# A change to a kernel

A Trainium2 kernel in raw Bass. Each change is traced through the code before it is run; then its result is given, and at the end why.

## The inputs

The reference program's inputs, by name, type and shape:

~~~text
x: float32 [8, 128, 256]
ctx_2048: float32 [8, 128, 256]
g_xattn: float32 [1]
g_ffn: float32 [1]
L0_ffn_wg_router: float32 [32, 256]
L0_ffn_w_gate: float32 [32, 256, 176]
L0_ffn_w_up: float32 [32, 256, 176]
L0_ffn_w_down: float32 [32, 176, 256]
L0_ffn_ws_gate: float32 [256, 352]
L0_ffn_ws_up: float32 [256, 352]
L0_ffn_ws_down: float32 [352, 256]
~~~

## The kernel

This version passes the check below. Parts that the changes do not touch are left out, as marked.

~~~python
import concourse.bass as bass
# ... lines 2 to 7 stand in the diff
ALU = mybir.AluOpType
ACT = mybir.ActivationFunctionType
AX = mybir.AxisListType
P = 128
B, T = 8, 256
NH, DH = 8, 16
PAIRS = 4
KC = 2
E, F, TOPK = 32, 176, 6
FH = F // 2
FS = 2 * F
FS_CHUNKS = [(0, 128), (128, 128), (256, 96)]
TOKENS = B * P
# ... lines 21 to 34 stand in the diff
    acc_dram = [nc.dram_tensor(f"acc{i}", (TOKENS + P, T), F32, kind="Internal").ap() for i in range(TILES)]
    with ExitStack() as ctx:
        def sb(name, shape, dt=F32):
# ... lines 38 to 50 stand in the diff
        tg = sb("tg", [P, 2])
# ... lines 52 to 64 stand in the diff
        rden = sb("rden", [P, 2, T])
        att = sb("att", [P, 2, T])
        x2 = sb("x2", [P, B, T])
        st1, mv1 = sb("st1", [P, B, 6]), sb("mv1", [P, B, 2])
        st2, mv2 = sb("st2", [P, B, 6]), sb("mv2", [P, B, 2])
        ve1, rstd1 = sb("ve1", [P, B]), sb("rstd1", [P, B])
        ve2, rstd2 = sb("ve2", [P, B]), sb("rstd2", [P, B])
        rows = sb("rows", [P, B, ROW])
        zT = sb("zT", [P, B, KC, P])
        m8, negm, esum, rsum = sb("m8", [P, B, 8]), sb("negm", [P, B]), sb("esum", [P, B]), sb("rsum", [P, B])
        ex, score = sb("ex", [P, B, E]), sb("score", [P, B, E])
        v8, idx8, idxf = sb("v8", [P, B, 8]), sb("idx8", [P, B, 8], U32), sb("idxf", [P, B, TOPK])
        onehot = sb("onehot", [P, 2, TOPK, E])
        chosen = sb("chosen", [P, B, E], BF16)
        before = sb("before", [P, B + 1, E], BF16)
        wsum, wrec, wgate = sb("wsum", [P, B]), sb("wrec", [P, B]), sb("wgate", [P, B])
        posk, over = sb("posk", [P, B, TOPK]), sb("over", [P, B, TOPK])
        prod = sb("prod", [P, 2, TOPK, E])
        dest_f = sb("dest_f", [P, B, TOPK])
        dest = sb("dest", [P, B, TOPK], U32)
        row0 = sb("row0", [P, ROW])
        cmax = sb("cmax", [P, 1])
# ... lines 87 to 107 stand in the diff
        s_cst, s_gate, s_wr, s_wsh = sem("consts_loaded"), sem("gates_loaded"), sem("router_loaded"), sem("shared_loaded")
        s_tg, s_setup, s_pconst, s_row0, s_wrps, s_wrT = (sem("tanh_gates"), sem("setup_dve"), sem("setup_pool"),
# ... lines 110 to 117 stand in the diff
        s_st2, s_mv2, s_ve2, s_rstd2, s_z = sem("ln2_stats"), sem("ln2_mv"), sem("ln2_eps"), sem("ln2_rstd"), sem("z_ready")
        s_zps, s_zT, s_lg = sem("z_turned"), sem("zT_ready"), sem("logits")
        s_m8, s_negm, s_ex, s_rsum, s_score = sem("max8"), sem("neg_max"), sem("exp_logits"), sem("rsum"), sem("router_score")
        s_v8, s_idx, s_idxf, s_oh, s_ch = sem("top8"), sem("top_idx"), sem("top_idx_f"), sem("onehot"), sem("chosen")
        s_wsum, s_weps, s_wrec, s_wg, s_w = sem("wsum"), sem("wsum_eps"), sem("wrec"), sem("wgate"), sem("row_weights")
        s_bef, s_pos, s_prod, s_posk = sem("before"), sem("positions"), sem("pos_prod"), sem("pos_k")
        s_over, s_d1, s_dest, s_scat = sem("over_cap"), sem("dest_raw"), sem("dest"), sem("scattered")
        s_cnt, s_cmax, s_flag = sem("counts"), sem("count_max"), sem("flag")
        s_shps, s_sg_s, s_h_s, s_hps_s, s_hT_s, s_y_s, s_base = (
            sem("sh_gu"), sem("sh_silu"), sem("sh_h"), sem("sh_hturned"), sem("sh_hT"), sem("sh_down"), sem("sh_base"))
        s_seed = [sem(f"sh_seeded{i}") for i in range(2)]
        s_w_in = [sem(f"expert_w_loaded{r}") for r in range(RING)]
        s_x_in = [sem(f"slots_loaded{r}") for r in range(RING)]
        s_xps, s_xT, s_wcol = sem("slots_turned"), sem("slots_T"), sem("slot_weights")
        s_gu = [sem(f"gate_up{t}") for t in range(TILES)]
        s_sg = [sem(f"silu{t}") for t in range(TILES)]
        s_h = [sem(f"hidden{t}") for t in range(TILES)]
        s_hps = [sem(f"hidden_turned{t}") for t in range(TILES)]
        s_hT = [sem(f"hidden_T{t}") for t in range(TILES)]
        s_y = [sem(f"down{t}") for t in range(TILES)]
        s_ys = [sem(f"y_scaled{t}") for t in range(TILES)]
        s_acc = [sem(f"acc_added{t}") for t in range(TILES)]
        s_go = sem("adds_begun")
        o_in, o_xps, o_xT, o_wcol, o_gu, o_sg, o_h, o_hps, o_hT, o_y, o_ys, o_acc = (
            sem("ov_in"), sem("ov_turned"), sem("ov_T"), sem("ov_wcol"), sem("ov_gu"), sem("ov_silu"), sem("ov_h"),
# ... lines 143 to 148 stand in the diff
            if isinstance(e, int):
                return v[e, :, first:first + tiles, :]
# ... lines 151 to 156 left out
        def load_weights(eng, e, r, done):
            eng.dma_start(wgu[:, r, :, 0:F], of_expert(w_gate, e, "e (c p) f -> e p c f", p=P)).then_inc(done, 16)
            eng.dma_start(wgu[:, r, :, F:2 * F], of_expert(w_up, e, "e (c p) f -> e p c f", p=P)).then_inc(done, 16)
            eng.dma_start(wd[:, r, :, :], of_expert(w_down, e, "e (c p) n -> e p c n", p=FH)).then_inc(done, 16)
        def experts(eng, body):
            body(0, 0)
            groups = (E - 1) // RING
            with eng.Fori(0, groups) as i:
                for j in range(RING):
                    body(i * RING + (j + 1), (j + 1) % RING)
            for e in range(1 + groups * RING, E):
                body(e, e % RING)
        @block.sync
# ... lines 170 to 182 stand in the diff
            sp.dma_start(acc_dram[0][TOKENS:TOKENS + P, :], row0[:, 0:T]).then_inc(s_acc0, 16)
            sp.dma_start(acc_dram[1].rearrange("(n p) r -> p n r", p=P),
                         row0[:, 0:T].unsqueeze(1).to_broadcast([P, B + 1, T])).then_inc(s_acc0, 16)
            sp.dma_start(wsg[:, :, :], ws_gate.rearrange("(c p) f -> p c f", p=P)).then_inc(s_wsh, 16)
            sp.dma_start(wsu[:, :, :], ws_up.rearrange("(c p) f -> p c f", p=P)).then_inc(s_wsh, 16)
            for c, (f0, n) in enumerate(FS_CHUNKS):
                sp.dma_start(wsd[0:n, c, :], ws_down[f0:f0 + n, :]).then_inc(s_wsh, 16)
            for e in range(RING):
                load_weights(sp, e, e, s_w_in[e])
            for b in range(B):
                sp.wait_ge(s_base, b + 1)
                sp.dma_start(acc_dram[0][b * P:(b + 1) * P, :], base[:, b % 2, :]).then_inc(s_seed[b % 2], 16)
# ... lines 195 to 198 left out
            with sp.Fori(0, E // RING - 1) as i:
                for r in range(RING):
                    for t in range(TILES):
                        sp.wait_ge(s_acc[t], i * (16 * RING) + 16 * (r + 1))
                    load_weights(sp, i * RING + (r + RING), r, s_w_in[r])
                    sp.dma_start(slot[:, r, :, :], slot_rows(i * RING + (r + RING), TILES)).then_inc(s_x_in[r], 16)
            for t in range(TILES):
                sp.wait_ge(s_acc[t], 16 * E)
            sp.wait_ge(s_flag, 1)
            n_max = sp.value_load(flag[0:1, 0:1], min_val=0, max_val=TOKENS)
            with sp.If(n_max > TILES * P):
                with sp.Fori(0, E) as e:
                    sp.wait_ge(o_free, e + 1)
# ... lines 212 to 218 stand in the diff
                    sp.dma_start(fin[:, (c * 2 + t) * half * T:(c * 2 + t + 1) * half * T].rearrange("p (n r) -> p n r", r=T),
                                 acc_dram[t][c * half * P:(c + 1) * half * P, :].rearrange("(n p) r -> p n r", p=P)
                                 ).then_inc(s_fin_in, 16)
            for c in range(2):
                sp.wait_ge(s_fin, c + 1)
                sp.dma_start(out[c * half:(c + 1) * half].rearrange("n p r -> p n r"),
                             fin[:, c * 2 * half * T:(c * 2 + 1) * half * T].rearrange("p (n r) -> p n r", r=T)
                             ).then_inc(s_out, 16)
            sp.wait_ge(s_out, 32)
            sp.wait_ge(s_acc0, 32)
            sp.wait_ge(s_init, 16)
        @block.tensor
        def _(pe):
# ... lines 232 to 261 stand in the diff
                    pe.wait_ge(s_p, PAIRS * (b + 1))
                    pe.wait_ge(s_vm, 2 * (b + 1))
# ... lines 264 to 276 stand in the diff
                pe.wait_ge(s_z, b + 1)
                pe.wait_ge(s_vm, 2 * min(b + 4, B))
                if b >= 1:
                    pe.wait_ge(s_zT, b)
                for c in range(KC):
                    last = pe.transpose(t_ps[:, c, :], rows[:, b, c * P:(c + 1) * P], ident)
# ... lines 283 to 289 stand in the diff
                for c in range(KC):
                    last = pe.matmul(logit_ps, zT[:, b, c, :], wrT[:, c, :], start=c == 0, stop=c == KC - 1)
                last.then_inc(s_lg, 1)
# ... lines 293 to 326 stand in the diff
                if b >= 2:
                    pe.wait_ge(s_h_s, b - 1)
                for k, w in enumerate((wsg, wsu)):
                    for c in range(KC):
                        last = pe.matmul(score_ps[:, b % 2, k, 0:FS], zT[:, b, c, :], w[:, c, :],
                                         start=c == 0, stop=c == KC - 1)
                last.then_inc(s_shps, 1)
            def sh_turn(b):
# ... lines 335 to 337 left out
                for c, (f0, n) in enumerate(FS_CHUNKS):
                    last = pe.transpose(bank[4 + b % 2][0:n, c * P:(c + 1) * P], hs[:, b % 2, f0:f0 + n], ident)
                last.then_inc(s_hps_s, 1)
            def sh_down(b):
# ... lines 342 to 344 left out
                for c, (f0, n) in enumerate(FS_CHUNKS):
                    last = pe.matmul(bank[6][:, 0:T], hsT[0:n, b % 2, c, :], wsd[0:n, c, :], start=c == 0, stop=c == 2)
# ... lines 347 to 363 left out
            def turn_slots(e, r, par):
                pe.wait_ge(s_x_in[r], e // RING * 16 + 16 if isinstance(e, int) else (e - r) * (16 // RING) + 16)
                if not (isinstance(e, int) and e < 2):
                    pe.wait_ge(s_xT, e - 1)
                for t in range(TILES):
                    for c in range(KC):
                        k = t * KC + c
                        last = pe.transpose(bank[par][:, k * P:(k + 1) * P], slot[:, r, t, c * P:(c + 1) * P], ident)
                last.then_inc(s_xps, 1)
            def gate_up(e, r, par, t):
                if t == 0:
                    pe.wait_ge(s_w_in[r], e // RING * 48 + 48 if isinstance(e, int) else (e - r) * (48 // RING) + 48)
                    pe.wait_ge(s_xT, e + 1)
# ... lines 377 to 383 stand in the diff
                pe.wait_ge(s_h[t], e + 1)
                if not (isinstance(e, int) and e == 0):
                    pe.wait_ge(s_hT[t], e)
                for c in range(2):
                    last = pe.transpose(bank[4 + t][0:FH, c * P:(c + 1) * P], h[:, t, c * FH:(c + 1) * FH], ident)
                last.then_inc(s_hps[t], 1)
            def down(e, r, t):
# ... lines 391 to 393 left out
                for c in range(2):
                    last = pe.matmul(bank[6 + t][:, 0:T], hT[:, t, c, :], wd[:, r, c, :], start=c == 0, stop=c == 1)
                last.then_inc(s_y[t], 1)
# ... lines 397 to 415 left out
            down(E - 1, (E - 1) % RING, 0)
            down(E - 1, (E - 1) % RING, 1)
            pe.wait_ge(s_flag, 1)
            n_max = pe.value_load(flag[0:1, 0:1], min_val=0, max_val=TOKENS)
            with pe.If(n_max > TILES * P):
                for t in range(TILES):
                    pe.wait_ge(s_ys[t], E)
                with pe.Fori(0, E) as e:
                    pe.wait_ge(o_in, e * 64 + 64)
                    for c in range(KC):
                        last = pe.transpose(bank[0][:, c * P:(c + 1) * P], slot[:, 0, 0, c * P:(c + 1) * P], ident)
# ... lines 427 to 433 stand in the diff
                    for c in range(2):
                        last = pe.transpose(bank[4][0:FH, c * P:(c + 1) * P], h[:, 0, c * FH:(c + 1) * FH], ident)
                    last.then_inc(o_hps, 1)
                    pe.wait_ge(o_hT, e + 1)
                    for c in range(2):
                        last = pe.matmul(bank[6][:, 0:T], hT[:, 0, c, :], wd[:, 0, c, :], start=c == 0, stop=c == 1)
                    last.then_inc(o_y, 1)
# ... lines 441 to 453 stand in the diff
                    act.wait_ge(s_pv, b - 2)
                for parity in range(2):
                    heads = "p c (i a d) -> p c i a d"
                    src = t_ps.rearrange(heads, i=PAIRS, a=2)[:, :, :, parity, :]
                    dst = vm[:, b % 3, parity, :, :].rearrange(heads, i=PAIRS, a=2)[:, :, :, parity, :]
                    act.copy(dst, src).then_inc(s_vm, 1)
            def exp_scores(b, i):
                act.wait_ge(s_sc, b * PAIRS + i + 1)
# ... lines 462 to 468 stand in the diff
                act.wait_ge(s_lnden, b + 1)
                if b >= 2:
                    act.wait_ge(s_att, b - 1)
                act.activation(rden[:, b % 2, :], lnden[:, b % 2, :], ACT.Exp, scale=-1.0).then_inc(s_rden, 1)
            def copy_zT(b):
                act.wait_ge(s_zps, b + 1)
                act.copy(zT[:, b, :, :], t_ps).then_inc(s_zT, 1)
            def exp_logits(b):
                act.wait_ge(s_lg, b + 1)
                act.wait_ge(s_negm, b + 1)
                act.activation(ex[:, b, :], logit_ps, ACT.Exp, bias=negm[:, b:b + 1],
                               accum_out=esum[:, b:b + 1]).then_inc(s_ex, 1)
# ... lines 481 to 489 stand in the diff
                if t >= 2:
                    inv_den(t - 2)
# ... lines 492 to 501 stand in the diff
                    exp_logits(t - 2)
            for b in range(B + 1):
                if b < B:
# ... lines 505 to 507 left out
                    act.activation(sgs[:, b % 2, :], score_ps[:, b % 2, 0, 0:FS], ACT.Silu).then_inc(s_sg_s, 1)
                if b >= 1:
# ... lines 510 to 513 left out
                    act.copy(hsT[:, k, 0:2, :], bank[4 + k][:, 0:2 * P].rearrange("p (c n) -> p c n", c=2))
# ... lines 515 to 525 left out
            def scale_y(e, r, t):
                act.wait_ge(s_y[t], e + 1)
                act.wait_ge(s_wcol, e + 1)
                act.activation(ysc[:, r, t, :], bank[6 + t][:, 0:T], ACT.Copy,
                               scale=wcol[:, r, t:t + 1]).then_inc(s_ys[t], 1)
# ... lines 531 to 546 left out
            with act.If(n_max > TILES * P):
                with act.Fori(0, E) as e:
                    act.wait_ge(o_gu, e + 1)
                    act.activation(sg[:, 0, :], bank[2][:, 0:F], ACT.Silu).then_inc(o_sg, 1)
                    act.wait_ge(o_hps, e + 1)
                    act.copy(hT[:, 0, :, :], bank[4][0:FH, 0:2 * P].rearrange("p (c n) -> p c n", c=2)).then_inc(o_hT, 1)
                    act.wait_ge(o_y, e + 1)
                    act.wait_ge(o_wcol, e + 1)
                    act.activation(ysc[:, 0, 0, :], bank[6][:, 0:T], ACT.Copy, scale=wcol[:, 0, 0:1]).then_inc(o_ys, 1)
        @block.vector
        def _(dve):
            def ln1_stats(b):
                dve.wait_ge(s_in[b], 32)
                dve.bn_stats(st1[:, b, :], xs[:, b, :]).then_inc(s_st1, 1)
                dve.wait_ge(s_st1, b + 1)
# ... lines 562 to 586 stand in the diff
                    dve.wait_ge(s_x2, b - 1)
                dve.tensor_tensor(att[:, b % 2, :], num_ps, rden[:, b % 2, :], ALU.mult).then_inc(s_att, 1)
                dve.wait_ge(s_att, b + 1)
                dve.scalar_tensor_tensor(out=x2[:, b, :], in0=att[:, b % 2, :], scalar=tg[:, 0:1], in1=xs[:, b, :],
                                         op0=ALU.mult, op1=ALU.add).then_inc(s_x2, 1)
# ... lines 592 to 595 left out
            def ln2(b):
                dve.wait_ge(s_rstd2, b + 1)
                dve.tensor_scalar(rows[:, b, 0:T], x2[:, b, :], mv2[:, b, 0:1], rstd2[:, b:b + 1],
                                  ALU.subtract, ALU.mult).then_inc(s_z, 1)
# ... lines 600 to 604 left out
            def choose(b):
# ... lines 606 to 633 left out
                dve.scalar_tensor_tensor(out=rows[:, b, W_AT:W_AT + E], in0=score[:, b, :], scalar=wgate[:, b:b + 1],
                                         in1=chosen[:, b, :], op0=ALU.mult, op1=ALU.mult).then_inc(s_w, 1)
            def destinations(b):
# ... lines 637 to 639 left out
                dve.tensor_tensor(prod[:, b % 2, :, :], onehot[:, b % 2, :, :],
                                  pos_ps.unsqueeze(1).to_broadcast([P, TOPK, E]), ALU.mult).then_inc(s_prod, 1)
                dve.wait_ge(s_prod, b + 1)
                dve.tensor_reduce(posk[:, b, :], prod[:, b % 2, :, :], AX.X, ALU.add).then_inc(s_posk, 1)
                dve.wait_ge(s_posk, b + 1)
                dve.tensor_scalar(over[:, b, :], posk[:, b, :], float(CAP), float(E * CAP), ALU.is_ge, ALU.mult).then_inc(s_over, 1)
                dve.scalar_tensor_tensor(out=dest_f[:, b, :], in0=idxf[:, b, :], scalar=float(CAP), in1=posk[:, b, :],
                                         op0=ALU.mult, op1=ALU.add).then_inc(s_d1, 1)
# ... lines 648 to 682 stand in the diff
            dve.wait_ge(s_cmax, 1)
            dve.tensor_copy(flag[:, :], cmax[:, :]).then_inc(s_flag, 1)
            for b in range(B + 2):
                if b < B:
# ... lines 687 to 689 left out
                    dve.tensor_tensor(hs[:, b % 2, :], score_ps[:, b % 2, 1, 0:FS], sgs[:, b % 2, :], ALU.mult).then_inc(s_h_s, 1)
                if b >= 2:
# ... lines 692 to 694 left out
                    dve.scalar_tensor_tensor(out=base[:, b % 2, :], in0=bank[6][:, 0:T], scalar=tg[:, 1:2],
                                             in1=x2[:, b - 2, :], op0=ALU.mult, op1=ALU.add).then_inc(s_base, 1)
            def copy_slots(e, par):
# ... lines 698 to 704 stand in the diff
                    dve.wait_ge(s_hps[t], e)
                dve.tensor_tensor(h[:, t, :], bank[2 + t][:, F:2 * F], sg[:, t, :], ALU.mult).then_inc(s_h[t], 1)
            copy_slots(0, 0)
            def expert(e, r):
                if not (isinstance(e, int) and e == E - 1):
                    copy_slots(e + 1, (r + 1) % 2)
                for t in range(TILES):
                    hidden(e, t)
            experts(dve, expert)
            dve.wait_ge(s_flag, 1)
            n_max = dve.value_load(flag[0:1, 0:1], min_val=0, max_val=TOKENS)
# ... lines 716 to 725 stand in the diff
                dve.tensor_tensor(fin[:, c * 2 * n:(c * 2 + 1) * n], fin[:, c * 2 * n:(c * 2 + 1) * n],
                                  fin[:, (c * 2 + 1) * n:(c * 2 + 2) * n], ALU.add).then_inc(s_fin, 1)
        @block.gpsimd
        def _(pool):
            pool.memset(row0[:, :], 0.0).then_inc(s_row0, 1)
            pool.wait_ge(s_row0, 1)
            pool.iota(row0[:, TOK_AT:TOK_AT + 1].bitcast(I32), pattern=[[0, 1]], base=TOKENS, channel_multiplier=1).then_inc(s_row0, 1)
            pool.iota(rows[:, :, TOK_AT:TOK_AT + 1].bitcast(I32), pattern=[[P, B], [0, 1]], base=0, channel_multiplier=1).then_inc(s_pconst, 1)
            pool.memset(before[:, 0, :], 0.0).then_inc(s_bef, 1)
            pool.wait_ge(s_cst, 16)
            pool.wait_ge(s_pconst, 1)
            def rstd(b, s_mv, mv, s_ve, ve, s_rs, rs):
                pool.wait_ge(s_mv, b + 1)
# ... lines 739 to 757 stand in the diff
            def count(b):
                pool.wait_ge(s_ch, b + 1)
                pool.wait_ge(s_bef, b + 1)
                pool.tensor_tensor(before[:, b + 1, :], before[:, b, :], chosen[:, b, :], ALU.add).then_inc(s_bef, 1)
            ln1 = (s_mv1, mv1, s_ve1, ve1, s_rstd1, rstd1)
# ... lines 763 to 778 stand in the diff
                pool.wait_ge(s_x_in[r], e // RING * 16 + 16 if isinstance(e, int) else (e - r) * (16 // RING) + 16)
                w = slot[:, r, :, W_AT + e:W_AT + e + 1] if isinstance(e, int) else slot[:, r, :, bass.ds(e + W_AT, 1)]
                pool.tensor_copy(wcol[:, r, :].unsqueeze(2), w).then_inc(s_wcol, 1)
            def add_rows(e, r, t):
# ... lines 783 to 786 left out
                pool.indirect_dma_start(
                    out=acc_dram[t][:, :],
                    out_offset=bass.IndirectOffsetOnAxis(ap=slot[:, r, t, TOK_AT:TOK_AT + 1].bitcast(U32), axis=0),
                    in_=ysc[:, r, t, :], in_offset=None, compute_op=ALU.add).then_inc(s_acc[t], 16)
# ... lines 791 to 803 left out
            with pool.If(n_max > TILES * P):
# ... lines 805 to 807 left out
                with pool.Fori(0, E) as e:
# ... lines 809 to 812 left out
                    pool.indirect_dma_start(
                        out=acc_dram[0][:, :],
                        out_offset=bass.IndirectOffsetOnAxis(ap=slot[:, 0, 0, TOK_AT:TOK_AT + 1].bitcast(U32), axis=0),
                        in_=ysc[:, 0, 0, :], in_offset=None, compute_op=ALU.add).then_inc(o_acc, 16)
# ... lines 817 to 821 left out
def _constants():
    import numpy as np
    c = np.zeros((P, C_END), np.float32)
    p = np.arange(P)
    c[:, C_IDENT:C_IDENT + P] = np.eye(P)
# ... lines 827 to 837 stand in the diff
    import concourse.bacc as _bacc
# ... lines 839 to 842 left out
    for name in _INS:
        a = _np.ascontiguousarray(inputs[name])
        arrays[f"in_{name}_dram"] = a
        args.append(nc.dram_tensor(f"in_{name}_dram", a.shape, _mybir.dt.from_np(a.dtype), kind="ExternalInput").ap())
    arrays["consts_dram"] = _constants()
    args.append(nc.dram_tensor("consts_dram", arrays["consts_dram"].shape, _mybir.dt.float32, kind="ExternalInput").ap())
    for i, (shape, dtype) in enumerate(_OUTS):
# ... lines 850 to 853 left out
~~~

## The check

Each version is built for the chip and then run in the instruction-level simulator with its race detector on. The run must end, and the outputs must be finite and agree with the reference within bounds. A version can fail by a data race, a semaphore race, a deadlock, NaN or inf, wrong values, a read of memory that it has not written, or a refusal by the build. The simulator fills memory that was never written with NaN and refuses most reads of bytes that still belong to an earlier tile.

## Change 1, to the kernel above

~~~diff
--- before.py
+++ after.py
@@ -2,6 +2,7 @@
 from concourse import mybir
 from contextlib import ExitStack
 F32 = mybir.dt.float32
+F32R = mybir.dt.float32r
 BF16 = mybir.dt.bfloat16
 U32 = mybir.dt.uint32
 I32 = mybir.dt.int32
@@ -21,14 +22,16 @@
 CAP = 2 * (TOKENS * TOPK // E)
 TILES = 2
 ALPHA, LN_EPS = 5.0, 1e-5
-NORM_EPS_SQ = 1e-24
-SHIFT = 2.0 ** 20
-UNSHIFT = 2.0 ** 10
+NORM_EPS = 1e-12
+SHIFT, UNSHIFT, LN_FLOOR = 2.0 ** 30, 2.0 ** 15, 2.0 ** -62
 ROW = T + E + 1
 W_AT, TOK_AT = T, T + E
+QC = 4
 RING = 4
-C_IDENT, C_BLOCK, C_TRI, C_IOTA, C_EVEN, C_ODD, C_ONES_E, C_ONES_O, C_HALF, C_END = (
-    0, 128, 256, 384, 416, 417, 418, 450, 482, 483)
+C_IDENT, C_BLOCK, C_TRI, C_IOTA, C_ONES_E, C_ONES_O, C_HALF, C_FLOOR, C_SMALL = (
+    0, 128, 256, 384, 416, 448, 480, 481, 482)
+SELK_W, SELQ_W = P + DH, P + 2 * DH
+C_END = C_SMALL + PAIRS * (SELK_W + SELQ_W)
 def flamingo_block_kernel(nc, x, ctx_kv, g_xattn, g_ffn, wg_router, w_gate, w_up, w_down,
                           ws_gate, ws_up, ws_down, consts, out):
     slots_dram = nc.dram_tensor("slot_rows", (E * CAP, ROW), F32, kind="Internal").ap()
@@ -38,13 +41,13 @@
             return ctx.enter_context(nc.sbuf_tensor(name, shape, dt))
         def sem(name):
             return ctx.enter_context(nc.semaphore(name))
-        cst = sb("cst", [P, C_END])
+        cst = sb("cst", [P, C_SMALL])
         ident = cst[:, C_IDENT:C_IDENT + P]
         head_block = cst[:, C_BLOCK:C_BLOCK + P]
         iota_e = cst[:, C_IOTA:C_IOTA + E]
-        even_mask, odd_mask = cst[:, C_EVEN:C_EVEN + 1], cst[:, C_ODD:C_ODD + 1]
         ones_half = [cst[:, C_ONES_E:C_ONES_E + 32], cst[:, C_ONES_O:C_ONES_O + 32]]
-        minus_half = cst[:, C_HALF:C_HALF + 1]
+        minus_half, ln_floor = cst[:, C_HALF:C_HALF + 1], cst[:, C_FLOOR:C_FLOOR + 1]
+        sel = sb("sel", [P, C_END - C_SMALL], F32R)
         tri = sb("tri", [P, P], BF16)
         ones_bf = sb("ones_bf", [P, P], BF16)
         gates = sb("gates", [P, 2])
@@ -52,13 +55,13 @@
         wr_sb = sb("wr_sb", [E, T])
         wrT = sb("wrT", [P, KC, E])
         xs = sb("xs", [P, B, T])
-        qc = sb("qc", [P, B, 2, T])
+        qc = sb("qc", [P, QC, 2, T])
         sq = sb("sq", [P, 2, 2 * T])
-        ssg = sb("ssg", [P, 2, 2 * T])
-        lns = sb("lns", [P, 2, 2 * T])
-        rnorm = sb("rnorm", [P, 2, 2 * T])
-        qeo = sb("qeo", [P, 2, 2, T])
-        kn = sb("kn", [P, 2, T])
+        rn = sb("rn", [P, 2, 2 * T])
+        qkn = sb("qkn", [P, 2, 2 * T])
+        hi, lo = sb("hi", [P, 2, 2 * T], F32R), sb("lo", [P, 2, 2 * T], F32R)
+        kst = sb("kst", [P, 2, PAIRS, T], F32R)
+        qst = sb("qst", [P, 2, PAIRS, 2, T], F32R)
         vm = sb("vm", [P, 3, 2, KC, P])
         probs = sb("probs", [P, 2, PAIRS, KC, 2 * T])
         lnden = sb("lnden", [P, 2, T])
@@ -87,21 +90,34 @@
         flag = sb("flag", [P, 1], I32)
         wsg, wsu = sb("wsg", [P, KC, FS]), sb("wsu", [P, KC, FS])
         wsd = sb("wsd", [P, 3, T])
-        sgs, hs = sb("sgs", [P, 2, FS]), sb("hs", [P, 2, FS])
-        hsT = sb("hsT", [P, 2, 3, P])
-        base = sb("base", [P, 2, T])
         wgu = sb("wgu", [P, RING, KC, 2 * F])
         wd = sb("wd", [FH, RING, 2, T])
         slot = sb("slot", [P, RING, TILES, ROW])
-        slotT = sb("slotT", [P, 2, TILES, KC, P])
         wcol = sb("wcol", [P, RING, TILES])
-        sg, h = sb("sg", [P, TILES, F]), sb("h", [P, TILES, F])
-        hT = sb("hT", [FH, TILES, 2, P])
-        ysc = sb("ysc", [P, RING, TILES, T])
+        pool_at = [0]
+        def reuse(*shape):
+            n = 1
+            for d in shape:
+                n *= d
+            v = probs_flat[:, pool_at[0]:pool_at[0] + n]
+            pool_at[0] += n
+            names = "abc"[:len(shape)]
+            spaced = " ".join(names)
+            return v.rearrange(f"p ({spaced}) -> p {spaced}", **dict(zip(names, shape)))
+        probs_flat = probs[:, :, :, :, :].rearrange("p a b c d -> p (a b c d)")
+        sel_in = probs_flat[:, 0:C_END - C_SMALL]
+        fin = probs_flat
+        sgs, hs = reuse(2, FS), reuse(2, FS)
+        hsT = reuse(2, 3, P)
+        base = reuse(2, T)
+        slotT = reuse(2, TILES, KC * P)
+        sg, h = reuse(TILES, F), reuse(TILES, F)
+        hT = reuse(TILES, 2, P)[0:FH]
+        ysc = reuse(RING, TILES, T)
         score_ps = ctx.enter_context(nc.psum_tensor("score_ps", [P, 2, KC, 512], F32))
         bank = [score_ps[:, i // 2, i % 2, :] for i in range(4)]
         bank += [ctx.enter_context(nc.psum_tensor(f"bank{i}", [P, 512], F32))[:, :] for i in range(4, 8)]
-        num_ps, den_ps, ss_ps = bank[4][:, 0:T], bank[5][:, 0:T], bank[6]
+        num_ps, den_ps, st_ps, ss_ps = bank[4][:, 0:T], bank[4][:, T:2 * T], bank[5], bank[6]
         t_ps = bank[7][:, 0:T].rearrange("p (c n) -> p c n", c=KC)
         logit_ps, pos_ps = bank[6][:, 0:E], bank[6][:, E:2 * E]
         s_in = [sem(f"in_loaded{b}") for b in range(B)]
@@ -110,8 +126,10 @@
                                                   sem("empty_row"), sem("router_turned"), sem("router_T"))
         s_init, s_acc0 = sem("slots_cleared"), sem("acc_seeded")
         s_st1, s_mv1, s_ve1, s_rstd1 = sem("ln1_stats"), sem("ln1_mv"), sem("ln1_eps"), sem("ln1_rstd")
-        s_q, s_sq, s_ss, s_guard = sem("q_ln"), sem("squares"), sem("sumsq"), sem("sumsq_guarded")
-        s_lnss, s_rn, s_qeo, s_kn = sem("ln_sumsq"), sem("rnorm"), sem("q_masked"), sem("k_normed")
+        s_q, s_sq, s_ss = sem("q_ln"), sem("squares"), sem("sumsq")
+        s_lnss, s_rn, s_qkn, s_hi, s_lo = sem("ln_sumsq"), sem("rnorm"), sem("qk_normed"), sem("qk_hi"), sem("qk_lo")
+        s_sel, s_zero, s_selc = sem("selections_loaded"), sem("zero_blocks"), sem("selections_cast")
+        s_fill, s_stk_a, s_stk_d = sem("stacks_filled"), sem("stacks_copied_act"), sem("stacks_copied_dve")
         s_vT, s_vm = sem("v_turned"), sem("v_masked")
         s_sc, s_p, s_pv = sem("scores"), sem("probs"), sem("pv_done")
         s_lnden, s_rden, s_att, s_x2 = sem("ln_den"), sem("rden"), sem("att_normed"), sem("x2_ready")
@@ -143,6 +161,7 @@
             sem("ov_hturned"), sem("ov_hT"), sem("ov_down"), sem("ov_y"), sem("ov_added"))
         o_free = sem("ov_expert_done")
         s_fin_in, s_fin, s_out = sem("acc_loaded"), sem("out_ready"), sem("out_stored")
+        STK_A, STK_D = (0, 0, 1, 2), (0, 1, 1, 2)
         block = ctx.enter_context(nc.Block())
         def slot_rows(e, tiles, first=0):
             v = slots_dram.rearrange("(e t p) r -> e p t r", e=E, p=P)
@@ -170,13 +189,19 @@
         def _(sp):
             sp.dma_start(xs[:, 0, :], x[0]).then_inc(s_in[0], 16)
             sp.dma_start(qc[:, 0, 1, :], ctx_kv[0]).then_inc(s_in[0], 16)
-            sp.dma_start(cst[:, :], consts).then_inc(s_cst, 16)
+            sp.dma_start(cst[:, :], consts[:, 0:C_SMALL]).then_inc(s_cst, 16)
+            sp.dma_start(sel_in, consts[:, C_SMALL:C_END]).then_inc(s_sel, 16)
             sp.dma_start(gates[:, 0:1], g_xattn.partition_broadcast(P)).then_inc(s_gate, 16)
             sp.dma_start(gates[:, 1:2], g_ffn.partition_broadcast(P)).then_inc(s_gate, 16)
-            sp.dma_start(wr_sb[:, :], wg_router).then_inc(s_wr, 16)
             for b in range(1, B):
                 sp.dma_start(xs[:, b, :], x[b]).then_inc(s_in[b], 16)
-                sp.dma_start(qc[:, b, 1, :], ctx_kv[b]).then_inc(s_in[b], 16)
+                if b < QC:
+                    sp.dma_start(qc[:, b, 1, :], ctx_kv[b]).then_inc(s_in[b], 16)
+            sp.dma_start(wr_sb[:, :], wg_router).then_inc(s_wr, 16)
+            for b in range(QC, B):
+                sp.wait_ge(s_vT, b - QC + 1)
+                sp.wait_ge(s_qkn, b - QC + 1)
+                sp.dma_start(qc[:, b % QC, 1, :], ctx_kv[b]).then_inc(s_in[b], 16)
             sp.wait_ge(s_row0, 2)
             sp.dma_start(slots_dram.rearrange("(n p) r -> p n r", p=P),
                          row0[:, :].unsqueeze(1).to_broadcast([P, E * CAP // P, ROW])).then_inc(s_init, 16)
@@ -212,7 +237,6 @@
                     load_weights(sp, e, 0, o_in)
                     sp.dma_start(slot[:, 0, 0, :], slot_rows(e, 1, TILES).rearrange("p t r -> p (t r)")).then_inc(o_in, 16)
                 sp.wait_ge(o_free, E + 1)
-            fin = probs[:, :, :, :, :].rearrange("p a b c d -> p (a b c d)")
             half = B // 2
             for c in range(2):
                 for t in range(TILES):
@@ -232,30 +256,49 @@
             def sumsq(b):
                 pe.wait_ge(s_sq, b + 1)
                 if b >= 1:
-                    pe.wait_ge(s_guard, b)
-                if b >= 4:
-                    pe.wait_ge(s_ex, b - 3)
+                    pe.wait_ge(s_lnss, b)
+                if b >= 5:
+                    pe.wait_ge(s_ex, b - 4)
+                if b >= 6:
+                    pe.wait_ge(s_prod, b - 5)
                 pe.matmul(ss_ps, head_block, sq[:, b % 2, :], start=True, stop=True).then_inc(s_ss, 1)
             def turn_v(b):
+                pe.wait_ge(s_in[b], 32)
                 if b >= 4:
                     pe.wait_ge(s_zT, b - 3)
                 elif b >= 1:
                     pe.wait_ge(s_vm, 2 * b)
                 for c in range(KC):
-                    last = pe.transpose(t_ps[:, c, :], qc[:, b, 1, c * P:(c + 1) * P], ident)
+                    last = pe.transpose(t_ps[:, c, :], qc[:, b % QC, 1, c * P:(c + 1) * P], ident)
                 last.then_inc(s_vT, 1)
+            def fill(b, j):
+                if j == 0:
+                    pe.wait_ge(s_hi, b + 1)
+                    pe.wait_ge(s_lo, b + 1)
+                if b >= 1 or j >= 1:
+                    pe.wait_ge(s_stk_a, STK_A[j] + 3 * b)
+                    pe.wait_ge(s_stk_d, STK_D[j] + 3 * b)
+                is_q = j // 2
+                for n in range(2):
+                    pair = j % 2 * 2 + n
+                    at = PAIRS * SELK_W + pair * SELQ_W if is_q else pair * SELK_W
+                    shift = 2 * DH if is_q else DH
+                    src = slice(0, T) if is_q else slice(T, 2 * T)
+                    pe.matmul(st_ps[:, n * T:(n + 1) * T], sel[:, at + shift:at + shift + P], hi[:, b % 2, src],
+                              start=True, stop=False)
+                    last = pe.matmul(st_ps[:, n * T:(n + 1) * T], sel[:, at:at + P], lo[:, b % 2, src],
+                                     start=False, stop=True)
+                last.then_inc(s_fill, 1)
             def scores(b, i):
                 n = b * PAIRS + i
                 if i == 0:
-                    pe.wait_ge(s_qeo, 2 * (b + 1))
-                    pe.wait_ge(s_kn, b + 1)
+                    pe.wait_ge(s_stk_a, 3 * (b + 1))
+                    pe.wait_ge(s_stk_d, 3 * (b + 1))
                 if n >= 2:
                     pe.wait_ge(s_p, n - 1)
-                q = 32 * i
                 for c in range(KC):
-                    last = pe.matmul(score_ps[:, i % 2, c, :], kn[q:q + 32, b % 2, c * P:(c + 1) * P],
-                                     qeo[q:q + 32, b % 2, :, :].rearrange("p a n -> p (a n)"), start=True, stop=True,
-                                     tile_position=(q, 0))
+                    last = pe.matmul(score_ps[:, i % 2, c, :], kst[:, b % 2, i, c * P:(c + 1) * P],
+                                     qst[:, b % 2, i, :, :].rearrange("p a n -> p (a n)"), start=True, stop=True)
                 last.then_inc(s_sc, 1)
             def pv(b, step):
                 if step == 0:
@@ -264,13 +307,14 @@
                     if b >= 1:
                         pe.wait_ge(s_att, b)
                         pe.wait_ge(s_lnden, b)
-                parity, c = step // 2, step % 2
-                for acc, den in ((num_ps, False), (den_ps, True)):
+                den, parity = step >= 2, step % 2
+                acc = den_ps if den else num_ps
+                for c in range(KC):
                     for i in range(PAIRS):
                         q = 32 * i
                         w = ones_half[parity] if den else vm[:, b % 3, parity, c, q:q + 32]
                         last = pe.matmul(acc[q:q + 32, :], w, probs[:, b % 2, i, c, parity * T:(parity + 1) * T],
-                                         start=step == 0, stop=step == 3)
+                                         start=(parity, c) == (0, 0), stop=(parity, c) == (1, KC - 1))
                 if step == 3:
                     last.then_inc(s_pv, 1)
             def turn_z(b):
@@ -283,7 +327,7 @@
                 last.then_inc(s_zps, 1)
             def logits(b):
                 pe.wait_ge(s_zT, b + 1)
-                pe.wait_ge(s_guard, min(b + 4, B))
+                pe.wait_ge(s_lnss, min(b + 5, B))
                 if b >= 1:
                     pe.wait_ge(s_ex, b)
                     pe.wait_ge(s_prod, b)
@@ -293,34 +337,41 @@
             def positions(b):
                 pe.wait_ge(s_ch, b + 1)
                 pe.wait_ge(s_bef, b + 1)
-                pe.wait_ge(s_guard, min(b + 5, B))
+                pe.wait_ge(s_lnss, min(b + 6, B))
                 pe.wait_ge(s_ex, b + 1)
                 pe.matmul(pos_ps, tri[:, :], chosen[:, b, :], start=True, stop=False)
                 pe.matmul(pos_ps, ones_bf[:, :], before[:, b, :], start=False, stop=True).then_inc(s_pos, 1)
             pe.wait_ge(s_cst, 16)
             sumsq(0)
-            pe.wait_ge(s_in[0], 32)
             turn_v(0)
+            sumsq(1)
+            pe.wait_ge(s_selc, 1)
+            for j in range(4):
+                fill(0, j)
             pe.wait_ge(s_wr, 16)
             for c in range(KC):
                 last = pe.transpose(bank[0][:, c * E:(c + 1) * E], wr_sb[:, c * P:(c + 1) * P], ident[0:E, 0:E])
             last.then_inc(s_wrps, 1)
             pe.wait_ge(s_wrT, 1)
+            pe.wait_ge(s_zero, 3)
+            pe.wait_ge(s_setup, 2)
             for t in range(B + 2):
                 for i in range(PAIRS):
                     if t < B:
                         scores(t, i)
+                    if t + 1 < B:
+                        fill(t + 1, i)
                     if 0 <= t - 1 < B:
                         pv(t - 1, i)
+                    if i == 0 and t + 2 < B:
+                        sumsq(t + 2)
                     if i == 0 and t + 1 < B:
-                        sumsq(t + 1)
-                        pe.wait_ge(s_in[t + 1], 32)
                         turn_v(t + 1)
-                    if i == 2 and t >= 3:
+                    if i == 1 and t >= 3:
                         positions(t - 3)
                     if i == 1 and t >= 2:
                         turn_z(t - 2)
-                    if i == 3 and t >= 2:
+                    if i == 2 and t >= 2:
                         logits(t - 2)
             def sh_gate_up(b):
                 pe.wait_ge(s_zT, b + 1)
@@ -377,7 +428,7 @@
                 if not (isinstance(e, int) and e == 0):
                     pe.wait_ge(s_h[t], e)
                 for c in range(KC):
-                    last = pe.matmul(bank[2 + t][:, 0:2 * F], slotT[:, par, t, c, :], wgu[:, r, c, :],
+                    last = pe.matmul(bank[2 + t][:, 0:2 * F], slotT[:, par, t, c * P:(c + 1) * P], wgu[:, r, c, :],
                                      start=c == 0, stop=c == KC - 1)
                 last.then_inc(s_gu[t], 1)
             def turn_hidden(e, t):
@@ -427,7 +478,7 @@
                     last.then_inc(o_xps, 1)
                     pe.wait_ge(o_xT, e + 1)
                     for c in range(KC):
-                        last = pe.matmul(bank[2][:, 0:2 * F], slotT[:, 0, 0, c, :], wgu[:, 0, c, :],
+                        last = pe.matmul(bank[2][:, 0:2 * F], slotT[:, 0, 0, c * P:(c + 1) * P], wgu[:, 0, c, :],
                                          start=c == 0, stop=c == KC - 1)
                     last.then_inc(o_gu, 1)
                     pe.wait_ge(o_h, e + 1)
@@ -441,13 +492,27 @@
         @block.scalar
         def _(act):
             def inv_norms(b):
-                act.wait_ge(s_guard, b + 1)
-                act.activation(lns[:, b % 2, :], ssg[:, b % 2, :], ACT.Ln, scale=SHIFT).then_inc(s_lnss, 1)
+                act.wait_ge(s_ss, b + 1)
+                if b >= 2:
+                    act.wait_ge(s_qkn, b - 1)
+                act.activation(rn[:, b % 2, :], ss_ps, ACT.Ln, bias=ln_floor, scale=SHIFT).then_inc(s_lnss, 1)
                 act.wait_ge(s_lnss, b + 1)
-                if b >= 2:
-                    act.wait_ge(s_qeo, 2 * (b - 1))
-                    act.wait_ge(s_kn, b - 1)
-                act.activation(rnorm[:, b % 2, :], lns[:, b % 2, :], ACT.Exp, scale=-0.5).then_inc(s_rn, 1)
+                act.activation(rn[:, b % 2, :], rn[:, b % 2, :], ACT.Exp, scale=-0.5).then_inc(s_rn, 1)
+            def high_part(b):
+                act.wait_ge(s_qkn, b + 1)
+                if b >= 2:
+                    act.wait_ge(s_fill, 4 * (b - 1))
+                act.copy(hi[:, b % 2, :], qkn[:, b % 2, :]).then_inc(s_hi, 1)
+            def copy_stack(b, j):
+                act.wait_ge(s_fill, 4 * b + j + 1)
+                if b >= 2 and j == 1:
+                    act.wait_ge(s_sc, PAIRS * (b - 1))
+                pairs = slice(j % 2 * 2, j % 2 * 2 + 2)
+                src = st_ps.rearrange("p (i n) -> p i n", i=2)
+                if j == 1:
+                    act.copy(kst[:, b % 2, pairs, :], src).then_inc(s_stk_a, 1)
+                else:
+                    act.copy(qst[0:64, b % 2, pairs, 0, :], src[0:64]).then_inc(s_stk_a, 1)
             def copy_v(b):
                 act.wait_ge(s_vT, b + 1)
                 if b >= 3:
@@ -462,7 +527,7 @@
                 if b >= 2 and i == 0:
                     act.wait_ge(s_pv, b - 1)
                 act.activation(probs[:, b % 2, i, :, :], score_ps[:, i % 2, :, :], ACT.Exp,
-                               scale=ALPHA * UNSHIFT).then_inc(s_p, 1)
+                               scale=ALPHA * UNSHIFT * UNSHIFT).then_inc(s_p, 1)
             def inv_den(b):
                 act.wait_ge(s_pv, b + 1)
                 act.activation(lnden[:, b % 2, :], den_ps, ACT.Ln).then_inc(s_lnden, 1)
@@ -481,9 +546,15 @@
             act.wait_ge(s_gate, 32)
             act.activation(tg[:, :], gates[:, :], ACT.Tanh).then_inc(s_tg, 1)
             act.preload_act_table_set("natural_log_exp_and_others")
-            act.wait_ge(s_setup, 3)
+            act.wait_ge(s_cst, 16)
             inv_norms(0)
+            high_part(0)
+            act.wait_ge(s_zero, 1)
             copy_v(0)
+            inv_norms(1)
+            for j in range(1, 4):
+                copy_stack(0, j)
+            high_part(1)
             act.wait_ge(s_wrps, 1)
             act.copy(wrT[:, :, :].rearrange("p c e -> p (c e)"), bank[0][:, 0:KC * E]).then_inc(s_wrT, 1)
             for t in range(B + 2):
@@ -492,10 +563,14 @@
                 for i in range(PAIRS):
                     if t < B:
                         exp_scores(t, i)
-                    if i == 0 and t + 1 < B:
-                        inv_norms(t + 1)
+                    if i >= 1 and t + 1 < B:
+                        copy_stack(t + 1, i)
+                    if i == 0 and t + 2 < B:
+                        inv_norms(t + 2)
                     if i == 1 and t + 1 < B:
                         copy_v(t + 1)
+                    if i == 2 and t + 2 < B:
+                        high_part(t + 2)
                     if i == 1 and t >= 2:
                         copy_zT(t - 2)
                 if t >= 2:
@@ -562,25 +637,38 @@
                 dve.bn_aggr(mv1[:, b, :], st1[:, b, :]).then_inc(s_mv1, 1)
             def q_and_squares(b):
                 dve.wait_ge(s_rstd1, b + 1)
-                dve.tensor_scalar(qc[:, b, 0, :], xs[:, b, :], mv1[:, b, 0:1], rstd1[:, b:b + 1],
+                if b >= QC:
+                    dve.wait_ge(s_qkn, b - QC + 1)
+                dve.tensor_scalar(qc[:, b % QC, 0, :], xs[:, b, :], mv1[:, b, 0:1], rstd1[:, b:b + 1],
                                   ALU.subtract, ALU.mult).then_inc(s_q, 1)
                 dve.wait_ge(s_q, b + 1)
                 if b >= 2:
                     dve.wait_ge(s_ss, b - 1)
-                qcb = qc[:, b, :, :].rearrange("p a n -> p (a n)")
+                qcb = qc[:, b % QC, :, :].rearrange("p a n -> p (a n)")
                 dve.tensor_tensor(sq[:, b % 2, :], qcb, qcb, ALU.mult).then_inc(s_sq, 1)
-            def guard(b):
-                dve.wait_ge(s_ss, b + 1)
-                if b >= 2:
-                    dve.wait_ge(s_lnss, b - 1)
-                dve.tensor_scalar(ssg[:, b % 2, :], ss_ps, NORM_EPS_SQ, None, ALU.max).then_inc(s_guard, 1)
-            def mask_q(b):
+            def normalise(b):
                 dve.wait_ge(s_rn, b + 1)
                 if b >= 2:
+                    dve.wait_ge(s_hi, b - 1)
+                    dve.wait_ge(s_lo, b - 1)
+                dve.scalar_tensor_tensor(out=qkn[:, b % 2, :], in0=rn[:, b % 2, :], scalar=1 / NORM_EPS / UNSHIFT,
+                                         in1=qc[:, b % QC, :, :].rearrange("p a n -> p (a n)"),
+                                         op0=ALU.min, op1=ALU.mult).then_inc(s_qkn, 1)
+            def low_part(b):
+                dve.wait_ge(s_hi, b + 1)
+                if b >= 2:
+                    dve.wait_ge(s_fill, 4 * (b - 1))
+                dve.tensor_tensor(lo[:, b % 2, :], qkn[:, b % 2, :], hi[:, b % 2, :].bitcast(F32), ALU.subtract).then_inc(s_lo, 1)
+            def copy_stack(b, j):
+                dve.wait_ge(s_fill, 4 * b + j + 1)
+                if b >= 2 and j == 0:
                     dve.wait_ge(s_sc, PAIRS * (b - 1))
-                for parity, mask in enumerate((even_mask, odd_mask)):
-                    dve.scalar_tensor_tensor(out=qeo[:, b % 2, parity, :], in0=qc[:, b, 0, :], scalar=mask,
-                                             in1=rnorm[:, b % 2, 0:T], op0=ALU.mult, op1=ALU.mult).then_inc(s_qeo, 1)
+                pairs = slice(j % 2 * 2, j % 2 * 2 + 2)
+                src = st_ps.rearrange("p (i n) -> p i n", i=2)
+                if j == 0:
+                    dve.tensor_copy(kst[:, b % 2, pairs, :], src).then_inc(s_stk_d, 1)
+                else:
+                    dve.tensor_copy(qst[64:P, b % 2, pairs, 1, :], src[64:P]).then_inc(s_stk_d, 1)
             def residual(b):
                 dve.wait_ge(s_rden, b + 1)
                 if b >= 2:
@@ -648,35 +736,49 @@
                 dve.wait_ge(s_over, b + 1)
                 dve.wait_ge(s_d1, b + 1)
                 dve.tensor_tensor(dest[:, b, :], dest_f[:, b, :], over[:, b, :], ALU.add).then_inc(s_dest, 1)
-            dve.memset(vm[:, :, :, :, :], 0.0).then_inc(s_setup, 1)
+            ln1_stats(0)
+            q_and_squares(0)
             dve.memset(ones_bf[:, :], 1.0).then_inc(s_setup, 1)
             dve.wait_ge(s_cst, 16)
             dve.tensor_copy(tri[:, :], cst[:, C_TRI:C_TRI + P]).then_inc(s_setup, 1)
-            ln1_stats(0)
-            q_and_squares(0)
             ln1_stats(1)
-            guard(0)
+            dve.wait_ge(s_sel, 16)
+            dve.tensor_copy(sel[:, :], sel_in).then_inc(s_selc, 1)
+            normalise(0)
             q_and_squares(1)
-            mask_q(0)
+            low_part(0)
+            copy_stack(0, 0)
+            ln1_stats(2)
+            copy_stack(0, 2)
+            normalise(1)
+            copy_stack(0, 3)
+            q_and_squares(2)
+            low_part(1)
             dve.wait_ge(s_tg, 1)
             for t in range(B + 3):
-                if 0 <= t - 2 < B:
+                late, early = 0 <= t - 2 < B, t + 1 < B
+                if early:
+                    copy_stack(t + 1, 0)
+                if late:
                     residual(t - 2)
-                if t + 1 < B:
-                    guard(t + 1)
+                if t + 3 < B:
+                    ln1_stats(t + 3)
                 if t + 2 < B:
-                    ln1_stats(t + 2)
-                if 0 <= t - 2 < B:
-                    ln2(t - 2)
+                    normalise(t + 2)
                 if t >= 3:
                     destinations(t - 3)
-                if t + 1 < B:
-                    mask_q(t + 1)
-                if 0 <= t - 2 < B:
+                if late:
+                    ln2(t - 2)
+                if early:
+                    copy_stack(t + 1, 2)
+                if t + 2 < B:
+                    low_part(t + 2)
+                if t + 3 < B:
+                    q_and_squares(t + 3)
+                if early:
+                    copy_stack(t + 1, 3)
+                if late:
                     top_logit(t - 2)
-                if t + 2 < B:
-                    q_and_squares(t + 2)
-                if 0 <= t - 2 < B:
                     choose(t - 2)
             dve.wait_ge(s_cnt, 1)
             dve.tensor_reduce(cmax[:, :], pos_ps, AX.X, ALU.max).then_inc(s_cmax, 1)
@@ -698,7 +800,7 @@
                 dve.wait_ge(s_xps, e + 1)
                 if not (isinstance(e, int) and e < 2):
                     dve.wait_ge(s_gu[TILES - 1], e - 1)
-                dve.tensor_copy(slotT[:, par, :, :, :].rearrange("p t c n -> p (t c n)"), bank[par]).then_inc(s_xT, 1)
+                dve.tensor_copy(slotT[:, par, :, :].rearrange("p t n -> p (t n)"), bank[par]).then_inc(s_xT, 1)
             def hidden(e, t):
                 dve.wait_ge(s_sg[t], e + 1)
                 if not (isinstance(e, int) and e == 0):
@@ -716,10 +818,9 @@
             with dve.If(n_max > TILES * P):
                 with dve.Fori(0, E) as e:
                     dve.wait_ge(o_xps, e + 1)
-                    dve.tensor_copy(slotT[:, 0, 0, :, :].rearrange("p c n -> p (c n)"), bank[0][:, 0:T]).then_inc(o_xT, 1)
+                    dve.tensor_copy(slotT[:, 0, 0, :], bank[0][:, 0:T]).then_inc(o_xT, 1)
                     dve.wait_ge(o_sg, e + 1)
                     dve.tensor_tensor(h[:, 0, :], bank[2][:, F:2 * F], sg[:, 0, :], ALU.mult).then_inc(o_h, 1)
-            fin = probs[:, :, :, :, :].rearrange("p a b c d -> p (a b c d)")
             n = B // 2 * T
             for c in range(2):
                 dve.wait_ge(s_fin_in, 64)
@@ -739,19 +840,13 @@
                 pool.tensor_scalar(ve[:, b:b + 1], mv[:, b, 1:2], LN_EPS, None, ALU.add).then_inc(s_ve, 1)
                 pool.wait_ge(s_ve, b + 1)
                 pool.tensor_tensor(rs[:, b:b + 1], ve[:, b:b + 1], minus_half, ALU.pow).then_inc(s_rs, 1)
-            def norm_k(b):
-                pool.wait_ge(s_rn, b + 1)
-                pool.wait_ge(s_in[b], 32)
-                if b >= 2:
-                    pool.wait_ge(s_sc, PAIRS * (b - 1))
-                pool.tensor_tensor(kn[:, b % 2, :], qc[:, b, 1, :], rnorm[:, b % 2, T:2 * T], ALU.mult).then_inc(s_kn, 1)
-            def scatter(b):
+            def scatter(b, ks):
                 pool.wait_ge(s_dest, b + 1)
                 pool.wait_ge(s_w, b + 1)
                 pool.wait_ge(s_z, b + 1)
                 if b == 0:
                     pool.wait_ge(s_init, 16)
-                for k in range(TOPK):
+                for k in ks:
                     pool.indirect_dma_start(
                         out=slots_dram[:, :], out_offset=bass.IndirectOffsetOnAxis(ap=dest[:, b, k:k + 1], axis=0),
                         in_=rows[:, b, :], in_offset=None, bounds_check=E * CAP - 1, oob_is_err=False).then_inc(s_scat, 16)
@@ -763,16 +858,22 @@
             ln2 = (s_mv2, mv2, s_ve2, ve2, s_rstd2, rstd2)
             rstd(0, *ln1)
             rstd(1, *ln1)
-            norm_k(0)
-            for t in range(B + 3):
+            pool.memset(vm[:, :, :, :, :], 0.0).then_inc(s_zero, 1)
+            pool.wait_ge(s_zero, 1)
+            pool.memset(qst[0:64, :, :, 1, :].bitcast(F32), 0.0).then_inc(s_zero, 1)
+            pool.wait_ge(s_zero, 2)
+            pool.memset(qst[64:P, :, :, 0, :].bitcast(F32), 0.0).then_inc(s_zero, 1)
+            pool.wait_ge(s_zero, 3)
+            rstd(2, *ln1)
+            for t in range(B + 4):
                 if 0 <= t - 2 < B:
                     rstd(t - 2, *ln2)
-                if t + 2 < B:
-                    rstd(t + 2, *ln1)
-                if t + 1 < B:
-                    norm_k(t + 1)
-                if t >= 3:
-                    scatter(t - 3)
+                if t >= 4:
+                    scatter(t - 4, range(0, 2))
+                if t + 3 < B:
+                    rstd(t + 3, *ln1)
+                if t >= 4:
+                    scatter(t - 4, range(2, TOPK))
                 if 0 <= t - 2 < B:
                     count(t - 2)
             def slot_weights(e, r):
@@ -827,11 +928,18 @@
     c[:, C_BLOCK:C_BLOCK + P] = p[:, None] // DH == p[None, :] // DH
     c[:, C_TRI:C_TRI + P] = p[:, None] < p[None, :]
     c[:, C_IOTA:C_IOTA + E] = np.arange(E)
-    c[:, C_EVEN] = (p // DH % 2 == 0) * UNSHIFT
-    c[:, C_ODD] = (p // DH % 2 == 1) * UNSHIFT
     c[:, C_ONES_E:C_ONES_E + DH] = 1
     c[:, C_ONES_O + DH:C_ONES_O + 2 * DH] = 1
     c[:, C_HALF] = -0.5
+    c[:, C_FLOOR] = LN_FLOOR
+    for i in range(PAIRS):
+        k_at, q_at = C_SMALL + i * SELK_W + DH, C_SMALL + PAIRS * SELK_W + i * SELQ_W + 2 * DH
+        for a in range(2):
+            for d in range(DH):
+                row = 2 * DH * i + DH * a + d
+                for u in range(2):
+                    c[row, k_at + 64 * a + 2 * DH * u + d] = 1
+                    c[row, q_at + 64 * a + DH * u + d] = 1
     return c
 def kernel(**inputs):
     import numpy as _np
~~~

### Trace

1. Hunks in order. F32R is added, along with SHIFT 2^30, LN_FLOOR, QC=4 and the selection constants (C_SMALL=482, C_END=482+4*(144+160)=1698). The `even_mask` and `odd_mask` columns go. Buffers: `sel`, `rn`, `qkn`, `hi`, `lo`, `kst`, `qst` are new, `qc` shrinks to 4 slots, and `ssg`, `lns`, `qeo`, `kn` go. `sgs` through `ysc` and `sel_in` become views of `probs`. PSUM: `den_ps` moves to bank 4, `st_ps` takes bank 5. Semaphores change accordingly. SP gets the `qc` ring. PE gets `fill`, 128-row scores and a new `pv` order. ACT, DVE and Pool get new helpers and schedules. `_constants` builds the selections.

2. Aliases in `probs` (2*4*2*512=8192 floats). `reuse` ends at 704, 1408, 2176, 2688, 3712, 4064, 4416, 4928, 6976, so it fits. `sel_in` covers 0..1215. Can `exp_scores(0,0)` overwrite it early? DVE reads it with `then_inc(s_selc, 1)`, PE has `pe.wait_ge(s_selc, 1)` before `fill`, and exp waits on `s_sc`. Ordered.

3. Can shared-expert data land on live probs? The last `pv(7,3)` precedes `sh_gate_up` on PE, and the Trainium skill's TensorE page says matmuls complete in program order. The consumers of `s_shps` and all later steps follow from it. `fin` uses 0..4095, over `sgs`, `hs`, `hsT`, `base`, `slotT`, `sg` and the start of `h`. SP first waits `s_acc[t]` at 16*E for both t, which lies behind all those reads outside the `n_max` branch; inside it `sp.wait_ge(o_free, E + 1)` does the same.

4. Space in floats: up to `qc` about 6246; then `sq` 1024, `rn` 1024, `qkn` 1024, `hi`+`lo` 2048, `kst` 2048, `qst` 4096, `vm` 1536, `probs` 8192, the rest about 19800. That is about 47000 floats, 184 KiB, clear of 208.

5. Selection maths. For K, hi uses columns from at+16, so ones at m=64a+32u+d; lo uses columns from at, so m=16+64a+32u+d. Rows per parity are hi, lo, hi, lo. For Q the shift is 32: hi at 64a+16u+d and lo at 32+64a+16u+d, giving hi, hi, lo, lo. The product sums hi*hi, lo*hi, hi*lo, lo*lo. The greatest column is at+127 in use and at+160 as a slice end, inside the widths. `row = 32i+16a+d` matches the heads.

6. Scaling: `rn` = 1/(2^15 sqrt(ss)), capped at 1e12/2^15; cosines are 2^-30 and exp scales by ALPHA*2^30. With ss=0, Ln(2^-62) gives Exp about 2^31, finite, then capped. Sound.

7. `st_ps` handshake. Copies per b: DVE j=0,2,3; ACT j=1,2,3, three each. `STK_A=(0,0,1,2)`, `STK_D=(0,1,1,2)`: fill(b,1) needs DVE's j=0, fill(b,2) needs ACT's j=1, fill(b,3) needs both j=2 copies, fill(b+1,0) needs 3+3. Exact. For j=2,3 ACT reads partitions 0..63 and DVE 64..127 of bank 5; the skill's PSUM page allows different quadrants of one bank together.

8. Bank 4 now holds both num and den. Does den's `start` break num? Steps 0,1 finish num with c=0,1 for both parities, and steps 2,3 do den, so no group is open when bits clear. ACT's `inv_den` and DVE's `residual` on one bank: residual waits `s_rden`, behind `s_lnden`. The next pv waits `s_att` b and `s_lnden` b. Closed.

9. Bank 6. Trip t: sumsq(t+2), positions(t-3), logits(t-2). sumsq(b) waits `s_ex` b-4 = t-2, so exp of logits(t-3) is done (and `negm` before it), and `s_prod` b-5 = t-3, so positions(t-4) is read. At t=3 sumsq(5) waits s_ex 1; at t=4 sumsq(6) waits s_prod 1. positions(t-3) waits `s_lnss` t+3 and `s_ex` t-2. logits(t-2) waits `s_lnss` t+3, `s_prod` t-2. All closed after the guard's removal, since ACT alone reads `ss_ps`.

10. `t_ps`: turn_v(t+1) waits `s_zT` t-2 or `s_vm`; turn_z(t-2) waits 2*(t+2), the copy of V(t+1). turn_v precedes turn_z on PE. Fine.

11. Buffer reuse. `qkn(b)` waits hi and lo b-1; `rn` waits qkn b-1; `hi` and `lo` wait fill 4(b-1), which also lies behind `s_lo`. `kst` and `qst` wait `s_sc` 4(b-1) at j=0 on DVE and j=1 on ACT, later j by program order. The SP load of `qc[b%4,1]` waits `s_vT` and `s_qkn` at b-3; the squares precede qkn on DVE. The q half is rewritten after `s_qkn` b-3.

12. Prologue deadlock question. DVE: q0, sel, normalise(0), q1, low(0), copy(0,0). PE: sumsq(0), turn_v(0), sumsq(1), fills. ACT: norms(0), high(0), V(0), norms(1), copies 1..3, high(1). DVE copy(0,2) needs fill(0,2), which needs ACT copy(0,1), which needs norms(1) and `s_zero` 1; Pool sets that after rstd(1), whose statistics precede it on DVE. q2 needs rstd(2), after three memsets. No cycle.

13. Steady trip t. DVE copy(t+1,0) needs fill(t+1,0), with hi and lo made in trip t-1. normalise(t+2) needs sumsq(t+2) at PE i=0. destinations(t-3) needs positions at i=1, after fill(t+1,1), already freed. ln2 then releases turn_z, before fill(t+1,2) and copy(t+1,2). low(t+2) needs ACT high at i=2, whose input is made. q(t+3) needs Pool rstd(t+3), which follows scatter(t-4) with dest from trip t-1. Last trips: the guards t+1, t+2, t+3 < B match on all engines; Pool runs to t=11 for scatter(7). No cycle.

14. Zero blocks: Pool memsets qst[0:64,...,1] and qst[64:,...,0], disjoint from the copies; PE waits `s_zero` 3. `vm` is cleared before copy_v(0) via `s_zero` 1. `tri` and `ones_bf` are covered by `s_setup` 2.

15. Operands: F32R meets F32R in every changed matmul, the N of 512 fits one bank, and start partitions are 0 and 64. The zeros enter `qst` through a float32 bitcast; the Trainium skill does not say that a builder minds this, and zero needs no rounding.

16. sh_turn into banks 4 and 5: bank 5's last copies were awaited by scores(7,0), which is stricter than needed. Lines 335 to 337 are left out; bank 4's order rests on the DVE chain from residual(7) to `hs`, if they wait for that as the data requires.

17. Weighing: no fault was found. The riskiest access is sumsq overwriting bank 6 under later logits and positions, closed by `pe.wait_ge(s_ex, b - 4)` and `pe.wait_ge(s_prod, b - 5)`. What remains is a build objection to float32r, so a pass is expected.

Verdict before the run: it passes the check (chance of passing: 82 in 100).

### Result

The version passed the check.

## Why change 1 passed

A near version failed with a data race:

~~~text
RaceCondition: Serialization hazard (Pool instruction with Q7 core 4 writing SBUF partitions 64-79 then Pool instruction with Q7 core 0 writing SBUF partitions 64-79): the earlier instruction is Pool instruction #14 and engine Pool is only synchronized with Pool instructions through #12 when the current instruction issues; two Q7 cores both reading, or both writing, the same 16 SBUF partitions at the same time can corrupt data and hang the Pool engine (seen on trn2 hardware). Make the Pool engine wait for the earlier instruction's completion before it issues the current one.
Earlier instruction:
I-2818 :  PL Memset out=[dt.float32@vm_set:[[1536, 128], [1, 1536]]] mode=Const constant=0 
[cut]
~~~

From that version to this one:

~~~diff
--- before.py
+++ after.py
@@ -354,4 +354,6 @@
             last.then_inc(s_wrps, 1)
             pe.wait_ge(s_wrT, 1)
+            pe.wait_ge(s_zero, 3)
+            pe.wait_ge(s_setup, 2)
             for t in range(B + 2):
                 for i in range(PAIRS):
@@ -857,7 +859,10 @@
             rstd(0, *ln1)
             rstd(1, *ln1)
-            pool.memset(vm[:, :, :, :, :], 0.0)
-            pool.memset(qst[0:64, :, :, 1, :].bitcast(F32), 0.0)
+            pool.memset(vm[:, :, :, :, :], 0.0).then_inc(s_zero, 1)
+            pool.wait_ge(s_zero, 1)
+            pool.memset(qst[0:64, :, :, 1, :].bitcast(F32), 0.0).then_inc(s_zero, 1)
+            pool.wait_ge(s_zero, 2)
             pool.memset(qst[64:P, :, :, 0, :].bitcast(F32), 0.0).then_inc(s_zero, 1)
+            pool.wait_ge(s_zero, 3)
             rstd(2, *ln1)
             for t in range(B + 4):
~~~

The place where this change could most easily have broken is the three Pool memsets that follow `rstd(1, *ln1)`.

The cores are counted from the operand's start partition (a settled fact). The memset of `vm` starts at partition 0, so core 4 writes partitions 64-79. The memset of `qst[64:P, ...]` starts at 64, so core 0 writes those same partitions. The bytes are disjoint, but the message's rule concerns two cores on the same 16 partitions. The skill's GPSIMD page adds that consecutive Pool instructions are not a barrier between cores.

The near version put only one `.then_inc(s_zero, 1)` on the last memset and had no waits between them. Its message names the `vm` memset, #14, with Pool synchronised only through #12. The later instruction is cut off, but core 0 writes partitions 64-79 only when the operand starts at 64, and among the printed Pool compute instructions only the `qst[64:P, ...]` memset does.

Here each memset increments `s_zero`. `pool.wait_ge(s_zero, 2)` stands before the memset that starts at 64, so both earlier ones are complete. `pool.wait_ge(s_zero, 3)` keeps `rstd(2, *ln1)`, whose operands start at 0, behind it. The near version lacked that wait too, but the printed part of its message reports only the earlier pair, so whether that later pair alone would fail is not shown.

`pe.wait_ge(s_zero, 3)` separately orders the zero blocks before the scores, and `act.wait_ge(s_zero, 1)` orders the cleared `vm` before `copy_v(0)`.

The trace in hindsight. The forecast was right, but its reasons miss the main risk. Step 14 asked whether bytes overlap ("disjoint from the copies") and which waits cover PE and ACT, but never compared the cores of successive Pool memsets. Step 12 noted "three memsets" only for deadlock.

Step 15 is false in "F32R meets F32R in every changed matmul": the reordered `pv` matmuls take `vm` or `ones_half` with `probs`, all F32. Their outputs `acc[q:q + 32, :]` also start at partitions 32 and 96, so "start partitions are 0 and 64" does not cover them either.

The other counts hold on recounting, among them `reuse` ending at 6976 of 8192 floats, three stack copies per engine per `b`, and Pool's last trip t=11.

The result settles step 15's doubt about the float32 bitcast memset in the build. Step 16 rested partly on left-out lines; the run found no race there. Behaviour on a chip remains not run.

To carry over. When a change places Pool compute instructions with different start partitions next to each other, count the Q7 cores from each operand's start, and where two cores touch the same 16 partitions look for a completion wait between the instructions, even if the bytes are disjoint.
